# A change to a kernel

A Trainium2 kernel in Tile for eight cores. Each change is traced through the code before it is run; then its result is given, and at the end why.

## The inputs

From the reference program:

~~~python
kernel_name = 'mk_xattn_ffn_d1_seqx_r4_634a4f'
~~~

The reference program's inputs, by name, type and shape, before any split over the cores:

~~~text
x: bfloat16 [8, 256, 512]
ctx_2048: bfloat16 [8, 256, 512]
L0_xattn_time_decay: bfloat16 [512]
L0_xattn_time_first: bfloat16 [512]
L0_ffn_gate_weight: bfloat16 [64, 512]
L0_ffn_Wg: bfloat16 [64, 352, 512]
L0_ffn_Wu: bfloat16 [64, 352, 512]
L0_ffn_Wd: bfloat16 [64, 512, 352]
L0_ffn_Sg: bfloat16 [704, 512]
L0_ffn_Su: bfloat16 [704, 512]
L0_ffn_Sd: bfloat16 [512, 704]
~~~

## The kernel

This version passes the check below.

~~~python
import numpy as np
from concourse import mybir
import concourse.bass as bass
from concourse.kernels.custom_comms.mesh import tile_mesh_einops_device
from concourse.libnrt import PhysicalAddress
from concourse.replica_groups import get_dma_mask_from_physical, logical_to_physical_core_id
bf = mybir.dt.bfloat16
f32 = mybir.dt.float32
i32 = mybir.dt.int32
u32 = mybir.dt.uint32
A = mybir.AluOpType
AF = mybir.ActivationFunctionType
AX = mybir.AxisListType
E8 = ("core_a", "core_b", "hbm")
RG = [list(range(8))]
NEG = -1e38
NT = 2048
DUM = 192
WKV_ORDER = (
        "kk1G kk2V kk0G P2V s2V P0V kk3G f2r2A s0G P3V dm2V P1V dr2A f22A f1r0V dm0V f1r2A d22A de2A s3G s1V B2V f2r0A n2a2G "
        "d20A dr0A dm3V f20A de0A dm1V ev2G f12A As2V dr1A d23A ev0G As0V de1A d21A f10A B0V f1r1A n2a0G den2G dn22V ev1V ev3G "
        "ln2A f11A ex2A dr3A f2r1A t10V t12G n2b2G de3A den0V f21A B1V *19 dn20G f1r3A ln0A n2c2G As1V den1V x12V f13A n2b0G ex0A "
        "f2r3A n2a1G B3V dn21V As3V den3V t11G f23A n2c0G ln1A n2b1V x10V t13V ex1A n2c1V x1b2A dn23G n2a3G x1l2V x11G x1b0A "
        "x1b1G mm2P *1 x1l1G n2b3V x1l0V mm0P *1 ln3A ex3A n2c3V x13V mm1P *1 x1b3V x1l3V mm3P "
)
def input_shard_spec():
    return {
        "x": (E8, None, None),
        "ctx_2048": (E8, None, None),
        "L0_ffn_Wg": (E8, None, None),
        "L0_ffn_Wu": (E8, None, None),
        "L0_ffn_Wd": (E8, None, None),
    }
def _const_table():
    r = np.arange(128)
    R, e, h = r // 16, (r // 2) % 8, r % 2
    j = 2 * R + h
    mprev = ((e[:, None] == e[None, :]) & (j[:, None] < j[None, :])).astype(np.float32)
    esel = (e[:, None] == np.arange(8)[None, :]).astype(np.float32)
    cols = np.stack([e * 4096.0, np.where(j == 15, (e + 1) * 4096.0, 0.0), h * 8.0 + R], 1)
    q = np.arange(16)
    p = (q[None, :] % 2) * 96 + r[:, None]
    m191 = (p == 191).astype(np.float32)
    sdum = np.where(m191 > 0, NT + DUM - 1, 0)
    return np.concatenate([mprev, esel, cols, p, m191, sdum, 1 - m191], 1).astype(np.float32)
def kernel(tc, ins, outs):
    nc = tc.nc
    x, ctx = ins["x"], ins["ctx_2048"]
    Wg, Wu, Wd = ins["L0_ffn_Wg"], ins["L0_ffn_Wu"], ins["L0_ffn_Wd"]
    Sg, Su, Sd = ins["L0_ffn_Sg"], ins["L0_ffn_Su"], ins["L0_ffn_Sd"]
    gate, td, tf = ins["L0_ffn_gate_weight"], ins["L0_xattn_time_decay"], ins["L0_xattn_time_first"]
    out = outs[0]
    V, S, G, PE = nc.vector, nc.scalar, nc.gpsimd, nc.tensor
    with (
        tc.tile_pool(name="c", bufs=1) as cp,
        tc.tile_pool(name="w", bufs=1) as wp,
        tc.tile_pool(name="dram", bufs=1, space=bass.MemoryType.DRAM) as dp,
        tc.tile_pool(name="ps", bufs=1, space=bass.MemoryType.PSUM) as pp,
        tc.tile_pool(name="r", bufs=2) as rp,
    ):
        kpc = tc.tile_pool(name="k", bufs=1)
        kp = kpc.__enter__()
        def ps(tag, bufs, shape, dt=f32):
            return pp.tile(shape, dt, tag=tag, bufs=bufs, name=f"ps{tag}")
        def after(later, earlier):
            tc.add_manual_dep(later if isinstance(later, mybir.Instruction) else later.ins, earlier.ins.name,
                              mybir.DependencyInfo(mybir.DependencyClass.NoSync, mybir.DependencyReason.DATA), reason="queue order")
        def exchange(out_ap, in_ap, stream, behind=None, trail=None, sizes=None, **pattern):
            with tc.collective(replica_groups=RG, shared_outs=[out_ap], sems=1, stream=stream) as cc:
                if behind is not None:
                    after(cc.barrier_signals[0], behind)
                inc = cc.remote_dma_broadcast_einops(out_ap, in_ap, remote_sem=cc.sems[0], sizes=sizes, **pattern)
                if trail is not None:
                    after(cc.triggers[-1], trail)
                cc.wait_inc(cc.sems[0], inc, acquire=[out_ap])
            return cc.triggers[-1]
        class Line:
            def __init__(self):
                self.last = None
            def __call__(self, i):
                if self.last is not None:
                    after(i, self.last)
                self.last = i
                return i
        class Queue:
            gate = last = None
            def group(self):
                self.gate = self.last
            def _put(self, i):
                if self.gate is not None:
                    after(i, self.gate)
                self.last = i
                return i
            def matmul(self, *a, **k):
                return self._put(nc.tensor.matmul(*a, **k))
            def transpose(self, *a, **k):
                return self._put(nc.tensor.transpose(*a, **k))
        PQ = Queue()
        PA = lambda shape, dt=f32: ps("A", 3, shape, dt)
        PT = lambda shape, dt=f32: ps("T", 1, shape, dt)
        PL = lambda shape, dt=f32: ps("L", 2, shape, dt)
        PO = lambda shape, dt=f32: ps("O", 2, shape, dt)
        S.preload_act_table_set("natural_log_exp_and_others")
        xT = cp.tile([128, 4, 256], bf, name="xT")
        vT = cp.tile([128, 4, 256], bf, name="vT")
        gTb = cp.tile([128, 4, 64], bf, name="gTb")
        nc.sync.dma_start_transpose(out=xT[:], in_=x[0, :, :])
        nc.sync.dma_start_transpose(out=vT[:], in_=ctx[0, :, :])
        nc.sync.dma_start_transpose(out=gTb[:], in_=gate[:, :])
        wu8 = cp.tile([8, 128], bf, name="wu8")
        S.dma_start(out=wu8[0:4, :], in_=td.rearrange("(k p) -> k p", p=128))
        S.dma_start(out=wu8[4:8, :], in_=tf.rearrange("(k p) -> k p", p=128))
        tab = nc.inline_tensor(_const_table(), name="xconst")
        NCOL = 128 + 8 + 3 + 64
        ct = cp.tile([128, NCOL], f32, name="ct")
        S.dma_start(out=ct[:], in_=tab[:, :])
        esel, ecol = ct[:, 128:136], ct[:, 136:139]
        pcon, m191, sdum, n191 = (ct[0:96, 139 + 16 * i:155 + 16 * i] for i in range(4))
        ones = cp.tile([128, 128], bf, name="ones")
        V.memset(ones[:], 1.0)
        onem = cp.tile([128, 128], bf, name="onem")
        V.memset(onem[:], 1.0 / 512)
        ident = cp.tile([128, 128], bf, name="ident")
        G.affine_select(out=ident[:], in_=ones[:], compare_op=A.is_equal, fill=0.0, base=0, pattern=[[-1, 128]], channel_multiplier=1)
        triu = cp.tile([128, 128], bf, name="triu")
        G.affine_select(out=triu[:], in_=ones[:], compare_op=A.is_ge, fill=0.0, base=0, pattern=[[1, 128]], channel_multiplier=-1)
        rho = cp.tile([128, 8, 192], f32, name="rho")
        G.iota(rho[:], pattern=[[4096, 8], [1, 192]], base=0, channel_multiplier=0, allow_small_or_imprecise_dtypes=True)
        mprev = cp.tile([128, 128], bf, name="mprev")
        G.tensor_copy(out=mprev[:], in_=ct[:, 0:128])
        eselb = cp.tile([128, 8], bf, name="eselb")
        G.tensor_copy(out=eselb[:], in_=esel)
        epsT = cp.tile([128, 1], f32, name="epsT")
        V.memset(epsT[:], 1e-5)
        yp = dp.tile([NT + DUM, 512], bf, name="yp")
        old = dp.tile([8, 512], bf, name="old")
        hd = dp.tile([NT + DUM, 512], bf, name="hd")
        sgT = wp.tile([128, 4, 704], bf, name="sgT")
        suT = wp.tile([128, 4, 704], bf, name="suT")
        sdT = wp.tile([128, 6, 512], bf, name="sdT")
        nc.sync.dma_start_transpose(out=sgT[:], in_=Sg[:, :])
        nc.sync.dma_start_transpose(out=suT[:], in_=Su[:, :])
        nc.sync.dma_start_transpose(out=sdT[:, 0:5, :], in_=Sd[:, 0:640])
        nc.sync.dma_start_transpose(out=sdT[:, 5:6, :], in_=Sd[:, 576:704])
        wgT = [wp.tile([128, 4, 2, 352], bf, name=f"wg{e}") for e in range(4)]
        wuT = [wp.tile([128, 4, 2, 352], bf, name=f"wu{e}") for e in range(4)]
        wdT = [wp.tile([128, 3, 2, 512], bf, name=f"wd{e}") for e in range(4)]
        load_q = Line()
        def load(send, behind=None):
            i = load_q(send())
            if behind is not None:
                tc.add_manual_dep(i.ins, behind.ins.name, mybir.DependencyInfo(mybir.DependencyClass.Sync, mybir.DependencyReason.DATA), reason="order of the DMA queue")
        def pair(i, parts=1):
            sends = []
            for w, W in ((wgT[i], Wg), (wuT[i], Wu)):
                n = 2 // parts
                for e in range(0, 2, n):
                    sends.append((w[:, :, e:e + n, :], W[2 * i + e:2 * i + e + n].rearrange("e m c -> (e m) c")))
            es = slice(2 * i, 2 * i + 2)
            wd = Wd[es].rearrange("e c m -> (e c) m")
            sends += [(wdT[i][:, 0:2], wd[:, 0:256]), (wdT[i][:, 2:3], wd[:, 224:352])]
            return [(lambda dst=dst, src=src: nc.sync.dma_start_transpose(out=dst.rearrange("p k e m -> p k (e m)"), in_=src)) for dst, src in sends]
        zt = cp.tile([128, 1024], bf, name="zt")
        V.memset(zt[:], 0.0)
        dummy = lambda d: lambda: nc.sync.dma_start(out=d[NT:NT + DUM, :].rearrange("(p k) c -> p (k c)", p=96), in_=zt[0:96, :])
        zero = lambda i: lambda: nc.sync.dma_start(out=yp[i * 256:(i + 1) * 256, :].rearrange("(p k) c -> p (k c)", p=128), in_=zt[:])
        for send in pair(0) + [dummy(hd)] + pair(1)[0:1]:
            load(send)
        vq, sq_, gq, pq = Line(), Line(), Line(), Line()
        kk = kp.tile([128, 4, 256], f32, name="kk")
        xc = kp.tile([128, 4, 256], f32, name="xc")
        sq = kp.tile([128, 4, 256], bf, name="sq")
        rs = kp.tile([128, 256], f32, name="rs")
        mp = PA([128, 256])
        for k in range(4):
            pq(PE.matmul(mp[:], lhsT=onem[:], rhs=xT[:, k, :], start=(k == 0), stop=(k == 3)))
        wups = PL([128, 8], bf)
        pq(PE.transpose(wups[:], wu8[:], ident[0:8, 0:8]))
        wu = cp.tile([128, 8], f32, name="wu")
        nw = cp.tile([128, 4], f32, name="nw")
        nu = cp.tile([128, 4], f32, name="nu")
        gmp = PL([128, 64])
        for k in range(4):
            pq(PE.matmul(gmp[:], lhsT=onem[:], rhs=gTb[:, k, :], start=(k == 0), stop=(k == 3)))
        vp = PA([128, 256])
        for k in range(4):
            vq(V.tensor_tensor(out=xc[:, k, :], in0=xT[:, k, :], in1=mp[:], op=A.subtract))
            sq_(S.activation(out=sq[:, k, :], in_=xc[:, k, :], func=AF.Square))
            pq(PE.matmul(vp[:], lhsT=onem[:], rhs=sq[:, k, :], start=(k == 0), stop=(k == 3)))
        gc = kp.tile([128, 4, 64], f32, name="gc")
        vq(V.tensor_tensor(out=gc[:], in0=gTb[:], in1=gmp[:].unsqueeze(1).to_broadcast([128, 4, 64]), op=A.subtract))
        ghi = cp.tile([128, 4, 64], bf, name="ghi")
        gq(G.tensor_copy(out=ghi[:], in_=gc[:]))
        glo = cp.tile([128, 4, 64], bf, name="glo")
        gq(G.tensor_tensor(out=glo[:], in0=gc[:], in1=ghi[:], op=A.subtract))
        sq_(S.activation(out=wu[:, 4:8], in_=wups[:, 4:8], func=AF.Copy))
        sq_(S.activation(out=nw[:], in_=wups[:, 0:4], func=AF.Exp))
        sq_(S.activation(out=nu[:], in_=wups[:, 4:8], func=AF.Copy, scale=-1.0))
        sq_(S.activation(out=wu[:, 0:4], in_=nw[:], func=AF.Copy, scale=-1.0))
        sq_(S.activation(out=rs[:], in_=vp[:], func=AF.Ln, bias=epsT[:]))
        sq_(S.activation(out=rs[:], in_=rs[:], func=AF.Exp, scale=-0.5))
        Pp = kp.tile([128, 4, 257], f32, name="Pp")
        Ap = kp.tile([128, 4, 257], f32, name="Ap")
        Bp = kp.tile([128, 4, 257], f32, name="Bp")
        G.memset(Pp[:, :, 0:1], NEG)
        G.memset(Ap[:, :, 0:1], 0.0)
        G.memset(Bp[:, :, 0:1], 0.0)
        x1 = kp.tile([128, 4, 256], f32, name="x1")
        x1b = cp.tile([128, 4, 256], bf, name="x1b")
        x1l = kp.tile([128, 4, 256], bf, name="x1l")
        lgp = PA([128, 2, 64])
        mp2 = PA([128, 256])
        names = ("dec", "d2", "e1", "e2", "ev")
        tmps = [{nm: kp.tile([128, 256], f32, name=f"w{nm}{c}")[:] for nm in names} for c in range(4)]
        for c in range(4):
            tmps[c]["s"] = tmps[c]["n2"] = kk[:, c, :]
            tmps[c]["den"] = xc[:, c, :]
        chunks_done = []
        def stage(op, c, eng):
            t = tmps[c]
            nw_c, u_c, nu_c, w_c = nw[:, c:c + 1], wu[:, 4 + c:5 + c], nu[:, c:c + 1], wu[:, c:c + 1]
            P0, A0, B0 = Pp[:, c, 0:256], Ap[:, c, 0:256], Bp[:, c, 0:256]
            vc = vT[:, c, :]
            E = {"V": V, "A": S, "G": G, "P": PE}[eng]
            def relu(out, bias, flip, flip_bias):
                if eng == "A":
                    return S.activation(out=out, in_=t["s"], func=AF.Relu, bias=flip_bias if flip else bias, scale=-1.0 if flip else 1.0)
                return V.tensor_scalar(out=out, in0=t["s"], scalar1=bias, scalar2=0.0, op0=A.add, op1=A.min if flip else A.max)
            def tt(out, a, b, o):
                return E.tensor_tensor(out=out, in0=a, in1=b, op=o)
            def ex(out, a, scale):
                return S.activation(out=out, in_=a, func=AF.Exp, scale=scale)
            if op == "kk":
                return tt(kk[:, c, :], xc[:, c, :], rs[:], A.mult)
            if op == "P":
                return V.tensor_tensor_scan(out=Pp[:, c, 1:257], data0=w_c.to_broadcast([128, 256]), data1=kk[:, c, :], initial=NEG, op0=A.add, op1=A.max)
            if op == "s":
                return tt(t["s"], kk[:, c, :], P0, A.subtract)
            if op == "dr":
                return relu(t["dec"], nw_c, False, None)
            if op == "de":
                return ex(t["dec"], t["dec"], -1.0)
            if op == "dm":
                return E.tensor_scalar(out=t["d2"], in0=t["s"], scalar1=nw_c, scalar2=0.0, op0=A.add, op1=A.min)
            if op == "d2":
                return ex(t["d2"], t["d2"], 1.0)
            if op == "f1r":
                return relu(t["e1"], u_c, False, None)
            if op == "f1":
                return ex(t["e1"], t["e1"], -1.0)
            if op == "f2r":
                t["flip"] = eng == "A"
                return relu(t["e2"], u_c, True, nu_c)
            if op == "f2":
                return ex(t["e2"], t["e2"], -1.0 if t["flip"] else 1.0)
            if op == "B":
                return V.tensor_tensor_scan(out=Bp[:, c, 1:257], data0=t["dec"], data1=t["d2"], initial=0.0, op0=A.mult, op1=A.add)
            if op == "ev":
                return tt(t["ev"], t["d2"], vc, A.mult)
            if op == "As":
                return V.tensor_tensor_scan(out=Ap[:, c, 1:257], data0=t["dec"], data1=t["ev"], initial=0.0, op0=A.mult, op1=A.add)
            if op == "den":
                return tt(t["den"], t["e1"], B0, A.mult)
            if op == "dn2":
                return tt(t["den"], t["den"], t["e2"], A.add)
            if op == "ln":
                return S.activation(out=t["den"], in_=t["den"], func=AF.Ln)
            if op == "ex":
                return ex(t["den"], t["den"], -1.0)
            if op == "n2a":
                return tt(t["n2"], t["e2"], vc, A.mult)
            if op == "t1":
                return tt(t["ev"], t["e1"], A0, A.mult)
            if op == "n2b":
                return tt(t["n2"], t["n2"], t["ev"], A.add)
            if op == "n2c":
                return tt(t["n2"], t["n2"], t["den"], A.mult)
            if op == "x1":
                return tt(x1[:, c, :], t["n2"], xT[:, c, :], A.add)
            if op == "x1b":
                return S.activation(out=x1b[:, c, :], in_=x1[:, c, :], func=AF.Copy) if eng == "A" else E.tensor_copy(out=x1b[:, c, :], in_=x1[:, c, :])
            if op == "x1l":
                return tt(x1l[:, c, :], x1[:, c, :], x1b[:, c, :], A.subtract)
            first, last = not chunks_done, len(chunks_done) == 3
            chunks_done.append(c)
            pq(PE.matmul(mp2[:], lhsT=onem[:], rhs=x1b[:, c, :], start=first, stop=last))
            for a, b in ((x1b, ghi), (x1b, glo), (x1l, ghi)):
                for tt_ in range(2):
                    i = pq(PE.matmul(lgp[:, tt_, :], lhsT=a[:, c, tt_ * 128:(tt_ + 1) * 128], rhs=b[:, c, :],
                                     start=(first and b is ghi and a is x1b and tt_ == 0), stop=(last and a is x1l and tt_ == 1)))
            return i
        lines = {"V": vq, "A": sq_, "G": gq, "P": pq}
        warm_ps = PL([64, 256])
        def warm(n):
            for _ in range(n):
                i = pq(PE.matmul(warm_ps[:], lhsT=ident[:, 0:64], rhs=zt[:, 0:256], start=True, stop=True))
                yield i
        for word in WKV_ORDER.split():
            if word[0] == "*":
                behind = vq.last.ins.name
                for i in warm(int(word[1:])):
                    tc.add_manual_dep(i.ins, behind, mybir.DependencyInfo(mybir.DependencyClass.Sync, mybir.DependencyReason.DATA), reason="in time with the scan")
                continue
            lines[word[-1]](stage(word[:-2], int(word[-2]), word[-1]))
        wkv_pool = gq.last
        xb2 = cp.tile([128, 4, 256], bf, name="xb2")
        vtp = PL([128, 2])
        tps = [PO([128, 512], bf), PT([128, 512], bf)]
        for k in range(4):
            vq(V.tensor_tensor(out=xb2[:, k, :], in0=x1[:, k, :], in1=mp2[:], op=A.subtract))
            sq_(S.activation(out=sq[:, k, :], in_=xb2[:, k, :], func=AF.Square))
        for what, k in (("turn", 0), ("turn", 1), ("var", 0), ("turn", 2), ("var", 1), ("turn", 3), ("var", 2), ("var", 3)):
            for t in range(2):
                if what == "turn":
                    pq(PE.transpose(tps[t][:, k * 128:(k + 1) * 128], xb2[:, k, t * 128:(t + 1) * 128], ident[:]))
                else:
                    pq(PE.matmul(vtp[:, t:t + 1], lhsT=sq[:, k, t * 128:(t + 1) * 128], rhs=onem[:, 0:1], start=(k == 0 and t == 0), stop=(k == 3 and t == 1)))
            if what == "turn" and k < 2:
                for _ in warm(1):
                    pass
        rst = cp.tile([128, 2], f32, name="rst")
        sq_(S.activation(out=rst[:], in_=vtp[:], func=AF.Ln, bias=epsT[:]))
        sq_(S.activation(out=rst[:], in_=rst[:], func=AF.Exp, scale=-0.5))
        PQ.last = pq.last
        shs = {}
        def shared_mm(which, t, half, pool):
            PQ.group()
            ps_ = pool([128, 352])
            for k in range(4):
                PQ.matmul(ps_[:], lhsT=xb2[:, k, t * 128:(t + 1) * 128], rhs=(sgT, suT)[which][:, k, half * 352:(half + 1) * 352], start=(k == 0), stop=(k == 3))
            shs[which, t, half] = ps_
        shared_mm(0, 0, 0, PA)
        shared_mm(1, 0, 0, PA)
        gm = kp.tile([128, 2, 8], f32, name="gm")
        vq(V.tensor_reduce(out=gm[:].rearrange("p t g -> p (t g)"), in_=lgp[:].rearrange("p t (g e) -> p (t g) e", e=8), axis=AX.X, op=A.max))
        g8 = kp.tile([128, 2, 8], f32, name="g8")
        for t in range(2):
            vq(V.max(out=g8[:, t, :], in_=gm[:, t, :]))
        pen = kp.tile([128, 2, 8], f32, name="pen")
        vq(V.tensor_tensor(out=pen[:], in0=gm[:], in1=g8[:, :, 2:3].to_broadcast([128, 2, 8]), op=A.is_ge))
        vq(V.tensor_scalar(out=pen[:], in0=pen[:], scalar1=-1.0, scalar2=1e30, op0=A.add, op1=A.mult))
        ml = kp.tile([128, 2, 64], f32, name="ml")
        vq(V.tensor_tensor(out=ml[:].rearrange("p t (g e) -> p (t g) e", e=8), in0=lgp[:].rearrange("p t (g e) -> p (t g) e", e=8),
                           in1=pen[:].rearrange("p t g -> p (t g)").unsqueeze(2).to_broadcast([128, 16, 8]), op=A.add))
        nb = kp.tile([128, 2], f32, name="nb")
        vq(V.scalar_tensor_tensor(out=nb[:], in0=g8[:, :, 0], scalar=-1.0, in1=rst[:], op0=A.mult, op1=A.mult))
        m8 = kp.tile([128, 2, 8], f32, name="m8")
        for t in range(2):
            vq(V.max(out=m8[:, t, :], in_=ml[:, t, :]))
        sel = kp.tile([128, 2, 64], bf, name="sel")
        vq(V.tensor_tensor(out=sel[:], in0=ml[:], in1=m8[:, :, 5:6].to_broadcast([128, 2, 64]), op=A.is_ge))
        ex = kp.tile([128, 2, 64], f32, name="ex")
        den_s = kp.tile([128, 2], f32, name="den_s")
        for t in range(2):
            sq_(S.activation(out=ex[:, t, :], in_=lgp[:, t, :], func=AF.Exp, scale=rst[:, t:t + 1], bias=nb[:, t:t + 1], accum_out=den_s[:, t:t + 1]))
        htok = cp.tile([128, 2, 512], bf, name="htok")
        for t in range(2):
            vq(V.tensor_scalar(out=htok[:, t, :], in0=tps[t][:], scalar1=rst[:, t:t + 1], scalar2=None, op0=A.mult))
        vq(V.reciprocal(out=den_s[:], in_=den_s[:]))
        wsel = kp.tile([128, 2, 64], bf, name="wsel")
        for t in range(2):
            vq(V.scalar_tensor_tensor(out=wsel[:, t, :], in0=ex[:, t, :], scalar=den_s[:, t:t + 1], in1=sel[:, t, :], op0=A.mult, op1=A.mult))
        LW = cp.tile([64, 2, 256], bf, name="LW")
        lwp = [PO([64, 256]), warm_ps]
        PQ.group()
        for t in range(2):
            PQ.matmul(lwp[t][:, 0:128], lhsT=sel[:, t, :], rhs=triu[:], start=True, stop=True)
        shared_mm(0, 0, 1, PA)
        PQ.group()
        for t in range(2):
            PQ.matmul(lwp[t][:, 128:256], lhsT=wsel[:, t, :], rhs=ident[:], start=True, stop=True)
        shared_mm(1, 0, 1, PL)
        for t in range(2):
            vq(V.tensor_copy(out=LW[:, t, :], in_=lwp[t][:]))
        last_exp = sq_.last
        X = cp.tile([128, 260], bf, name="X")
        hdv = hd[0:NT, :].rearrange("(k R p) f -> k R p f", R=8, k=2)
        sent = exchange(hdv[0], htok[:, 0, :], "h", behind=wkv_pool, repeat="R p f -> S R p f")
        sent = exchange(X[:, 0:256], LW[:], "w", behind=wkv_pool, trail=sent, rearrange="R (S e) h f -> S (R e h) f")
        sent = exchange(hdv[1], htok[:, 1, :], "g", behind=wkv_pool, trail=sent, repeat="R p f -> S R p f")
        kpc.__exit__(None, None, None)
        lpc = tc.tile_pool(name="late", bufs=1, reuse_waits="tile")
        lt = lpc.__enter__()
        sact = cp.tile([128, 6, 256], bf, name="sact")
        base = cp.tile([128, 2, 512], f32, name="base")
        ats = [rp.tile([128, 704], bf, name="at") for _ in range(2)]
        def shared_gate(t, half):
            sg = rp.tile([128, 352], bf, name="sg")
            after(S.activation(out=sg[:], in_=shs[0, t, half][:], func=AF.Silu, scale=rst[:, t:t + 1]), last_exp)
            V.scalar_tensor_tensor(out=ats[t][:, half * 352:(half + 1) * 352], in0=shs[1, t, half][:], scalar=rst[:, t:t + 1], in1=sg[:], op0=A.mult, op1=A.mult)
        def shared_turn(t):
            PQ.group()
            ps_ = PT([128, 6, 128], bf)
            for c in range(6):
                m0 = c * 128 if c < 5 else 576
                PQ.transpose(ps_[:, c, :], ats[t][:, m0:m0 + 128], ident[:])
            S.activation(out=sact[:, :, t * 128:(t + 1) * 128], in_=ps_[:], func=AF.Copy)
        outs_ps = {}
        def shared_out(t, cs=range(6)):
            PQ.group()
            if 0 in cs:
                outs_ps[t] = PO([128, 512])
            o = outs_ps[t]
            tok = slice(t * 128, (t + 1) * 128)
            for c in cs:
                lo = 64 if c == 5 else 0
                PQ.matmul(o[:], lhsT=sact[lo:128, c, tok], rhs=sdT[lo:128, c, :], start=(c == 0), stop=False)
            if 5 in cs:
                for k in range(4):
                    PQ.matmul(o[:, k * 128:(k + 1) * 128], lhsT=x1b[:, k, tok], rhs=ident[:], start=False, stop=(k == 3))
                S.activation(out=base[:, t, :], in_=o[:], func=AF.Copy)
        shared_gate(0, 0)
        shared_gate(0, 1)
        shared_mm(0, 1, 0, PA)
        shared_mm(1, 1, 0, PA)
        shared_gate(1, 0)
        shared_turn(0)
        cnt = cp.tile([128, 1], f32, name="cnt")
        V.tensor_copy(out=cnt[:], in_=X[:, 127:128])
        cps = PL([128, 16])
        PQ.group()
        PQ.matmul(cps[:, 0:1], lhsT=mprev[:], rhs=X[:, 127:128], start=True, stop=True)
        PQ.matmul(cps[:, 8:16], lhsT=X[:, 127:128].to_broadcast([128, 128]), rhs=eselb[:], start=True, stop=True)
        shared_mm(0, 1, 1, PA)
        shared_mm(1, 1, 1, PA)
        shared_gate(1, 1)
        ab = cp.tile([128, 2], f32, name="ab")
        V.tensor_tensor(out=ab[:, 0:1], in0=cps[:, 0:1], in1=ecol[:, 0:1], op=A.add)
        V.tensor_scalar(out=ab[:, 1:2], in0=ab[:, 0:1], scalar1=cnt[:], scalar2=ecol[:, 1:2], op0=A.add, op1=A.max)
        nem = cp.tile([128, 8], f32, name="nem")
        V.tensor_scalar(out=nem[:], in0=cps[:, 8:16], scalar1=-1.0, scalar2=191.0, op0=A.add, op1=A.max)
        V.scalar_tensor_tensor(out=rho[:, :, 191], in0=nem[:], scalar=-191.0, in1=rho[:, :, 191], op0=A.add, op1=A.add)
        V.tensor_scalar(out=X[:, 256:257], in0=cps[:, 0:1], scalar1=-1.0, scalar2=None, op0=A.mult)
        V.scalar_tensor_tensor(out=X[:, 257:258], in0=cps[:, 0:1], scalar=-1.0, in1=X[:, 256:257], op0=A.mult, op1=A.subtract)
        G.tensor_copy(out=X[:, 258:259], in_=ecol[:, 2:3])
        oh = cp.tile([128, 8, 192], bf, name="oh")
        tokf = cp.tile([96, 16], f32, name="tokf")
        wsl = cp.tile([96, 16], f32, name="wsl")
        pl = cp.tile([96, 16], f32, name="pl")
        idg = cp.tile([96, 16], i32, name="idg")
        ids = cp.tile([96, 16], i32, name="ids")
        tmp = cp.tile([96, 16], f32, name="tmp")
        chain, m01s = [], []
        def finish(steps):
            for _ in steps:
                pass
        def lists(e0, e1, PS=PL):
            es, gs, n = slice(e0, e1), slice(2 * e0, 2 * e1), e1 - e0
            qs = range(2 * e0, 2 * e1)
            ga = rp.tile([128, 2, 192], bf, name="ga")
            first = V.tensor_scalar(out=ga[:, 0:n, :], in0=rho[:, es, :], scalar1=ab[:, 0:1], scalar2=None, op0=A.is_ge)
            if chain:
                after(first, chain[-1])
            chain.append(first)
            hot = V.scalar_tensor_tensor(out=oh[:, es, :], in0=rho[:, es, :], scalar=ab[:, 1:2], in1=ga[:, 0:n, :], op0=A.is_lt, op1=A.mult)
            chain.append(hot)
            if m01s:
                after(hot, m01s[-1])
            yield
            lhs = lambda q: oh[:, q // 2, (q % 2) * 96:(q % 2) * 96 + 96]
            sp = PS([96, 4, 4])
            PQ.group()
            for i, q in enumerate(qs):
                PQ.matmul(sp[:, i, 0:3], lhsT=lhs(q), rhs=X[:, 256:259], start=True, stop=True)
            found = V.scalar_tensor_tensor(out=pl[:, gs], in0=sp[:, 0:2 * n, 0], scalar=1.0, in1=pst[:, gs], op0=A.add, op1=A.add)
            after(found, chain[-1])
            V.tensor_tensor(out=pl[:, gs], in0=pl[:, gs], in1=sp[:, 0:2 * n, 1], op=A.add)
            V.tensor_scalar(out=tokf[:, gs], in0=sp[:, 0:2 * n, 2], scalar1=128.0, scalar2=None, op0=A.mult)
            lps = []
            for q0 in range(2 * e0, 2 * e1, 2):
                if q0 > 2 * e0:
                    yield
                    PQ.group()
                lp = PL([96, 2, 256])
                lw = rp.tile([96, 2, 128], f32, name="lw")
                for i in range(2):
                    PQ.matmul(lp[:, i, :], lhsT=lhs(q0 + i), rhs=X[:, 0:256], start=True, stop=True)
                for i in range(2):
                    qc = slice(q0 + i, q0 + i + 1)
                    j1 = rp.tile([96, 128], bf, name="j1")
                    V.tensor_scalar(out=j1[:], in0=lp[:, i, 0:128], scalar1=pl[:, qc], scalar2=0.0, op0=A.is_lt, op1=A.add, accum_out=tmp[:, qc])
                S.activation(out=lw[:], in_=lp[:, :, 128:256], func=AF.Copy)
                lps.append((q0, lp, lw))
            V.tensor_tensor(out=tokf[:, gs], in0=tokf[:, gs], in1=tmp[:, gs], op=A.add)
            V.scalar_tensor_tensor(out=tmp[:, gs], in0=tokf[:, gs], scalar=float(NT), in1=pcon[:, gs], op0=A.is_ge, op1=A.mult)
            found = V.tensor_tensor(out=idg[:, gs], in0=tokf[:, gs], in1=tmp[:, gs], op=A.add)
            chain.append(found)
            after(V.tensor_tensor(out=tokf[:, gs], in0=tokf[:, gs], in1=tmp[:, gs], op=A.add), found)
            for q0, lp, lw in lps:
                yield
                found = chain[-1]
                for i in range(2):
                    qc = slice(q0 + i, q0 + i + 1)
                    j2 = rp.tile([96, 128], bf, name="j2")
                    weigh = V.scalar_tensor_tensor(out=j2[:], in0=lp[:, i, 0:128], scalar=pl[:, qc], in1=lw[:, i, :], op0=A.is_equal, op1=A.mult, accum_out=wsl[:, qc])
                    after(weigh, found)
                chain.append(weigh)
            V.tensor_tensor(out=wsl[:, gs], in0=wsl[:, gs], in1=m191[:, gs], op=A.max)
            V.tensor_tensor(out=tmp[:, gs], in0=tokf[:, gs], in1=n191[:, gs], op=A.mult)
            V.tensor_tensor(out=ids[:, gs], in0=tmp[:, gs], in1=sdum[:, gs], op=A.add)
            yield
        l0, l1 = lists(0, 1, PO), lists(1, 2, PO)
        next(l0)
        pst = cp.tile([96, 16], f32, name="pst")
        V.tensor_tensor(out=pst[:].rearrange("p (e h) -> p e h", h=2), in0=m191.rearrange("p (e h) -> p e h", h=2),
                        in1=nem[0:96, :].unsqueeze(2).to_broadcast([96, 8, 2]), op=A.mult)
        pst_op = V.tensor_tensor(out=pst[:], in0=pst[:], in1=pcon, op=A.max)
        thr = cp.tile([128, 1], f32, name="thr")
        thr_op = V.tensor_scalar(out=thr[:], in0=cps[:, 0:1], scalar1=-1.0, scalar2=192.0, op0=A.mult, op1=A.add)
        after(pst_op, chain[-1])
        after(thr_op, chain[-1])
        next(l0)
        shared_out(0, range(0, 3))
        next(l1)
        next(l1)
        shared_turn(1)
        shared_out(0, range(3, 6))
        shared_out(1, range(0, 3))
        gts, bts = {}, {}
        def gather(e, behind=None):
            gts[e] = []
            for q in (2 * e, 2 * e + 1):
                gt = rp.tile([96, 512], bf, name="gt", bufs=8)
                got = G.indirect_dma_start(out=gt[:], out_offset=None, in_=hd[:, :],
                                           in_offset=bass.IndirectOffsetOnAxis(ap=idg[:, q:q + 1].bitcast(u32), axis=0))
                if behind is not None:
                    after(got, behind)
                gts[e].append(gt)
            return got
        def turn(e, behind=None, halves=(0, 1)):
            PQ.group()
            cs = slice(halves[0] * 96, halves[-1] * 96 + 96)
            bt_ps = PT([128, 4, 192], bf)
            for hh in halves:
                for k in range(4):
                    PQ.transpose(bt_ps[:, k, hh * 96:(hh + 1) * 96], gts[e][hh][:, k * 128:(k + 1) * 128], ident[0:96, 0:96])
            if e not in bts:
                bts[e] = rp.tile([128, 4, 192], bf, name="bt")
            if 1 <= e <= 4 or e == 0 and halves == (0,):
                S.activation(out=bts[e][:, :, cs], in_=bt_ps[:, :, cs], func=AF.Copy)
                return
            copy = V.tensor_copy(out=bts[e][:, :, cs], in_=bt_ps[:, :, cs])
            if behind is not None:
                after(copy, behind)
            chain.append(copy)
        def up(e, halves=(0, 1), between=None):
            wg, wu_ = (w[e // 2][:, :, e % 2, :] for w in (wgT, wuT))
            bt, n = bts[e], 96 * len(halves)
            cs = slice(halves[0] * 96, halves[0] * 96 + n)
            act, sgl = (rp.tile([128, 3, 192], bf, name=name)[:, :, 0:n] for name in ("act", "sgl"))
            PQ.group()
            g01, u01, gu2 = PA([128, 2, n]), PA([128, 2, n]), PA([128, 2, n])
            for dst, wt in ((g01, wg), (u01, wu_)):
                for c in range(2):
                    for k in range(4):
                        PQ.matmul(dst[:, c, :], lhsT=wt[:, k, c * 128:(c + 1) * 128], rhs=bt[:, k, cs], start=(k == 0), stop=(k == 3))
            S.activation(out=sgl[:, 0:2, :], in_=g01[:], func=AF.Silu)
            m01s.append(V.tensor_tensor(out=act[:, 0:2, :], in0=u01[:], in1=sgl[:, 0:2, :], op=A.mult))
            if between is not None:
                between()
                PQ.group()
            for i, wt in enumerate((wg, wu_)):
                for k in range(4):
                    PQ.matmul(gu2[:, i, :], lhsT=wt[:, k, 224:352], rhs=bt[:, k, cs], start=(k == 0), stop=(k == 3))
            S.activation(out=sgl[:, 2, :], in_=gu2[:, 0, :], func=AF.Silu)
            gated = V.tensor_tensor(out=act[:, 2, :], in0=gu2[:, 1, :], in1=sgl[:, 2, :], op=A.mult)
            for hh in halves:
                acts[e, hh] = (act, (hh - halves[0]) * 96)
            return gated
        def down(e, hh):
            wd = wdT[e // 2][:, :, e % 2, :]
            q = 2 * e + hh
            act, h0 = acts.pop((e, hh))
            hs = slice(h0, h0 + 96)
            ot = rp.tile([96, 512], bf, name="ot", bufs=6)
            ca = 512 if e < 6 else 288
            for cs, pool in ((slice(0, ca), PO), (slice(ca, 512), PL)):
                if cs.start == 512:
                    continue
                o = pool([96, 512])
                PQ.group()
                PQ.matmul(o[:, cs], lhsT=act[:, 0, hs], rhs=wd[:, 0, cs], start=True, stop=False)
                PQ.matmul(o[:, cs], lhsT=act[0:96, 1, hs], rhs=wd[0:96, 1, cs], start=False, stop=False)
                PQ.matmul(o[:, cs], lhsT=act[:, 2, hs], rhs=wd[:, 2, cs], start=False, stop=True)
                if cs.start == 0:
                    S.activation(out=ot[:, cs], in_=o[:, cs], func=AF.Copy, scale=wsl[:, q:q + 1])
                else:
                    V.tensor_scalar(out=ot[:, cs], in0=o[:, cs], scalar1=wsl[:, q:q + 1], scalar2=None, op0=A.mult)
                yield
            if hh == 1:
                nc.sync.dma_start(out=old[e:e + 1, :], in_=ot[95:96, :])
            sc = G.indirect_dma_start(out=yp[:, :], out_offset=bass.IndirectOffsetOnAxis(ap=ids[:, q:q + 1].bitcast(u32), axis=0),
                                      in_=ot[:], in_offset=None, compute_op=A.add)
            if hh == 1:
                tc.declare_no_dep(sc.ins, scs[2 * e].ins, reason="the two halves of one expert's slots hold distinct rows")
            for p in (scs[2 * e - 2:2 * e] if e else ()):
                tc.add_manual_dep(sc.ins, p.ins.name, mybir.DependencyInfo(mybir.DependencyClass.Sync, mybir.DependencyReason.DATA),
                                  reason="the experts' rows add up one expert after the other")
            scs.append(sc)
            PQ.group()
        acts, scs = {}, []
        every = [lt.tile([128, 7, 256], bf, name=f"every{i}") for i in range(4)]
        mark = cp.tile([1, 4], f32, name="mark")
        late_loads = {0: [zero(i) for i in range(4)], 1: [zero(i) for i in range(4, 8)] + [dummy(yp)], 3: pair(1, 2)[2:] + pair(2, 2) + pair(3, 2)}
        marked = [None]
        def fetch(e):
            got = gather(e, marked[0])
            marked[0] = G.memset(mark[:, e:e + 1], 0.0)
            after(marked[0], got)
            for send in late_loads.get(e, ()):
                load(send, marked[0])
        fetch(0)
        fetch(1)
        turn(0, halves=(0,))
        shared_out(1, range(3, 6))
        turn(0, chain[-1], halves=(1,))
        l23 = lists(2, 4, PT)
        for e in range(6):
            if e == 0:
                up(0, (0,))
                next(l23)
                gated = up(0, (1,))
                finish(l0)
                next(l23)
            else:
                if e in (1, 3):
                    ls = lists(e + 3, e + 5)
                    next(ls)
                gated = up(e)
                chain.append(gated)
                if e == 1:
                    finish(l23)
                if e in (2, 4):
                    finish(ls)
            turn(e + 1, gated)
            if e in (1, 3):
                next(ls)
            if 1 < e:
                gather(e + 2, scs[-1])
            finish(down(e, 0))
            if e == 0:
                finish(l1)
                next(l23)
                fetch(2)
                fetch(3)
            finish(down(e, 1))
            if e in (1, 3):
                next(ls)
        late = scs[-1]
        for e in (6, 7):
            gated = up(e, (0,))
            if e == 6:
                turn(7, gated)
            early = down(e, 0)
            up(e, (1,), between=lambda: next(early))
            finish(early)
            finish(down(e, 1))
        th = cp.tile([64, 2], f32, name="th")
        exchange(th[:], thr[:], "w", behind=late, sizes={"h": 2, "e": 8}, rearrange="G (S e h) f -> S (G e) (h f)")
        ovf = cp.tile([64, 2, 128], bf, name="ovf")
        for t in range(2):
            V.scalar_tensor_tensor(out=ovf[:, t, :], in0=LW[:, t, 0:128], scalar=th[:, t:t + 1], in1=LW[:, t, 128:256], op0=A.is_ge, op1=A.mult)
        ypv = yp[0:NT, :].rearrange("(k S p) (h c) -> k h S p c", S=8, k=2, h=2)
        ov = out.rearrange("r (k p) (h c) -> k h p r c", p=128, h=2)
        ol = cp.tile([64, 512], bf, name="ol")
        ys = [lt.tile([128, 8, 256], bf, name=f"ys{i}") for i in range(4)]
        idle_ps = PA([128, 512])
        PQ.group()
        for _ in range(22):
            PQ.matmul(idle_ps[:], lhsT=ident[:], rhs=zt[:, 0:512], start=True, stop=True)
        PQ.group()
        fin = [cp.tile([128, 256], bf, name=f"fin{i}") for i in range(4)]
        with tc.collective(replica_groups=RG, shared_outs=[ol[:]] + [t[:] for t in ys + every], sems=10, stream="y") as cc:
            after(cc.barrier_signals[0], late)
            part, done, home, sent = cc.sems[0:4], cc.sems[4], cc.sems[5:9], cc.sems[9]
            def send(i):
                return cc.remote_dma_broadcast_einops(ys[i][:], ypv[i // 2, i % 2], remote_sem=part[i], local_sem=done, rearrange="R S p c -> S p R c")
            inc_ol = cc.remote_dma_broadcast_einops(ol[:], old[:, :], remote_sem=part[0], local_sem=done, repeat="R e c -> S (R e) c")
            incs = [send(i) for i in range(3)]
            for i in range(4):
                if i == 1:
                    incs.append(send(3))
                if i == 0:
                    cc.wait_inc(part[0], inc_ol + incs[0], acquire=[ol[:], ys[0][:]])
                else:
                    cc.wait_inc(part[i], incs[i], acquire=[ys[i][:]])
                t, h = i // 2, i % 2
                cs = slice(h * 256, (h + 1) * 256)
                o = PO([128, 256])
                for r in range(8):
                    PQ.matmul(o[:], lhsT=ident[:], rhs=ys[i][:, r, :], start=(r == 0), stop=False)
                PQ.matmul(o[:], lhsT=ovf[:, t, :], rhs=ol[:, cs], start=False, stop=True)
                V.tensor_tensor(out=fin[i][:], in0=o[:], in1=base[:, t, cs], op=A.add)
                for arm in tc.SwitchCoreId([mybir.EngineType.Pool]):
                    me = arm.logical % 8
                    phys = lambda r: logical_to_physical_core_id(arm.logical - me + r, arm.node_id_4)
                    root = phys(0)
                    pa = PhysicalAddress.from_phys(root, node_id=arm.node_id_4)
                    if me:
                        mask = get_dma_mask_from_physical(arm.pa.phys, root)
                        cc.remote_dma(every[i][:, me - 1, :], fin[i][:], remote_sem=home[i], local_sem=sent, pid=pa.pnc, routing_id=pa.rid,
                                      dma_engine_mask=mask)
                        if i == 3:
                            cc.wait_inc(sent, 4 * bin(mask).count("1"), acquire_for_writing=[f[:] for f in fin], block_collective=True)
                    else:
                        n = sum(bin(get_dma_mask_from_physical(phys(r), root)).count("1") for r in range(1, 8))
                        cc.wait_inc(home[i], n, acquire=[every[i][:]])
            cc.wait_inc(done, 5 * nc.gpsimd.remote_dma_broadcast_local_sem_inc, acquire_for_writing=[old[:, :], yp[0:NT, :]], block_collective=True)
        with tc.If(nc.sync.partition_id() == 0):
            own = lambda i: nc.sync.dma_start(out=ov[i // 2, i % 2][:, 0, :], in_=fin[i][:])
            rest = lambda i: nc.sync.dma_start(out=ov[i // 2, i % 2][:, 1:8, :], in_=every[i][:])
            for store, i in ((own, 0), (own, 1), (rest, 0), (own, 2), (rest, 1), (own, 3), (rest, 2), (rest, 3)):
                store(i)
        lpc.__exit__(None, None, None)
~~~

## The check

Each version is built for the chip and then run in the instruction-level simulator with its race detector on. The run must end, and the outputs must be finite and agree with the reference within bounds. A version can fail by a data race, a semaphore race, a deadlock, NaN or inf, wrong values, a read of memory that it has not written, or a refusal by the build. The simulator fills memory that was never written with NaN and refuses most reads of bytes that still belong to an earlier tile. Tile gives a tile its slot at its first write; tiles of one tag take their slots in the order in which the code first writes them, while other ready work may be reordered; a deadlock over slots is found when the kernel is built.

## Change 1, to the kernel above

~~~diff
--- before.py
+++ after.py
@@ -384,10 +384,13 @@
         sact = cp.tile([128, 6, 256], bf, name="sact")
         base = cp.tile([128, 2, 512], f32, name="base")
         ats = [rp.tile([128, 704], bf, name="at") for _ in range(2)]
-        def shared_gate(t, half):
+        def shared_gate(t, half, behind=None):
             sg = rp.tile([128, 352], bf, name="sg")
             after(S.activation(out=sg[:], in_=shs[0, t, half][:], func=AF.Silu, scale=rst[:, t:t + 1]), last_exp)
-            V.scalar_tensor_tensor(out=ats[t][:, half * 352:(half + 1) * 352], in0=shs[1, t, half][:], scalar=rst[:, t:t + 1], in1=sg[:], op0=A.mult, op1=A.mult)
+            gated = V.scalar_tensor_tensor(out=ats[t][:, half * 352:(half + 1) * 352], in0=shs[1, t, half][:], scalar=rst[:, t:t + 1], in1=sg[:], op0=A.mult, op1=A.mult)
+            if behind is not None:
+                after(gated, behind)
+            return gated
         def shared_turn(t):
             PQ.group()
             ps_ = PT([128, 6, 128], bf)
@@ -416,14 +419,15 @@
         shared_gate(1, 0)
         shared_turn(0)
         cnt = cp.tile([128, 1], f32, name="cnt")
-        V.tensor_copy(out=cnt[:], in_=X[:, 127:128])
+        counted = V.tensor_copy(out=cnt[:], in_=X[:, 127:128])
+        for i in range(3):
+            load(zero(i), counted)
         cps = PL([128, 16])
         PQ.group()
         PQ.matmul(cps[:, 0:1], lhsT=mprev[:], rhs=X[:, 127:128], start=True, stop=True)
         PQ.matmul(cps[:, 8:16], lhsT=X[:, 127:128].to_broadcast([128, 128]), rhs=eselb[:], start=True, stop=True)
         shared_mm(0, 1, 1, PA)
         shared_mm(1, 1, 1, PA)
-        shared_gate(1, 1)
         ab = cp.tile([128, 2], f32, name="ab")
         V.tensor_tensor(out=ab[:, 0:1], in0=cps[:, 0:1], in1=ecol[:, 0:1], op=A.add)
         V.tensor_scalar(out=ab[:, 1:2], in0=ab[:, 0:1], scalar1=cnt[:], scalar2=ecol[:, 1:2], op0=A.add, op1=A.max)
@@ -505,17 +509,26 @@
         V.tensor_tensor(out=pst[:].rearrange("p (e h) -> p e h", h=2), in0=m191.rearrange("p (e h) -> p e h", h=2),
                         in1=nem[0:96, :].unsqueeze(2).to_broadcast([96, 8, 2]), op=A.mult)
         pst_op = V.tensor_tensor(out=pst[:], in0=pst[:], in1=pcon, op=A.max)
-        thr = cp.tile([128, 1], f32, name="thr")
-        thr_op = V.tensor_scalar(out=thr[:], in0=cps[:, 0:1], scalar1=-1.0, scalar2=192.0, op0=A.mult, op1=A.add)
         after(pst_op, chain[-1])
-        after(thr_op, chain[-1])
+        next(l1)
         next(l0)
         shared_out(0, range(0, 3))
         next(l1)
-        next(l1)
+        chain.append(shared_gate(1, 1, chain[-1]))
+        thr = cp.tile([128, 1], f32, name="thr")
+        thr_op = V.tensor_scalar(out=thr[:], in0=cps[:, 0:1], scalar1=-1.0, scalar2=192.0, op0=A.mult, op1=A.add)
+        after(thr_op, chain[-1])
         shared_turn(1)
         shared_out(0, range(3, 6))
+        l23 = lists(2, 4, PT)
+        next(l23)
+        finish(l0)
         shared_out(1, range(0, 3))
+        next(l23)
+        finish(l1)
+        next(l23)
+        shared_out(1, range(3, 6))
+        finish(l23)
         gts, bts = {}, {}
         def gather(e, behind=None):
             gts[e] = []
@@ -536,7 +549,7 @@
                     PQ.transpose(bt_ps[:, k, hh * 96:(hh + 1) * 96], gts[e][hh][:, k * 128:(k + 1) * 128], ident[0:96, 0:96])
             if e not in bts:
                 bts[e] = rp.tile([128, 4, 192], bf, name="bt")
-            if 1 <= e <= 4 or e == 0 and halves == (0,):
+            if 1 <= e <= 4 or e == 0:
                 S.activation(out=bts[e][:, :, cs], in_=bt_ps[:, :, cs], func=AF.Copy)
                 return
             copy = V.tensor_copy(out=bts[e][:, :, cs], in_=bt_ps[:, :, cs])
@@ -601,7 +614,7 @@
         acts, scs = {}, []
         every = [lt.tile([128, 7, 256], bf, name=f"every{i}") for i in range(4)]
         mark = cp.tile([1, 4], f32, name="mark")
-        late_loads = {0: [zero(i) for i in range(4)], 1: [zero(i) for i in range(4, 8)] + [dummy(yp)], 3: pair(1, 2)[2:] + pair(2, 2) + pair(3, 2)}
+        late_loads = {1: [zero(i) for i in range(3, 8)] + [dummy(yp)], 3: pair(1, 2)[2:] + pair(2, 2) + pair(3, 2)}
         marked = [None]
         def fetch(e):
             got = gather(e, marked[0])
@@ -609,27 +622,19 @@
             after(marked[0], got)
             for send in late_loads.get(e, ()):
                 load(send, marked[0])
-        fetch(0)
-        fetch(1)
+        for e in range(4):
+            fetch(e)
         turn(0, halves=(0,))
-        shared_out(1, range(3, 6))
-        turn(0, chain[-1], halves=(1,))
-        l23 = lists(2, 4, PT)
         for e in range(6):
             if e == 0:
-                up(0, (0,))
-                next(l23)
+                up(0, (0,), between=lambda: turn(0, halves=(1,)))
                 gated = up(0, (1,))
-                finish(l0)
-                next(l23)
             else:
                 if e in (1, 3):
                     ls = lists(e + 3, e + 5)
                     next(ls)
                 gated = up(e)
                 chain.append(gated)
-                if e == 1:
-                    finish(l23)
                 if e in (2, 4):
                     finish(ls)
             turn(e + 1, gated)
@@ -638,11 +643,6 @@
             if 1 < e:
                 gather(e + 2, scs[-1])
             finish(down(e, 0))
-            if e == 0:
-                finish(l1)
-                next(l23)
-                fetch(2)
-                fetch(3)
             finish(down(e, 1))
             if e in (1, 3):
                 next(ls)
~~~

### Trace

**Step 1. The diff, hunk by hunk.**
- `shared_gate` gains `behind` and returns its Vector write `gated`, which reads the PSUM tiles `shs[0/1, t, half]` and writes `ats[t]`.
- After `cnt`, three `zero(i)` loads (i = 0..2) go out behind `counted`; they write rows 0..767 of `yp`. `shared_gate(1, 1)` leaves this spot.
- In the list section, the first `next(l1)` moves before the second `next(l0)`. `shared_gate(1, 1, chain[-1])` and `thr_op` (a reader of `cps`, tag L) move behind the second `next(l1)`. `l23` is created earlier, and l0, l1 and l23 are all finished here. Tags touched include ga, lw, j1, j2, sg (2 slots each), PSUM A (3), L (2), O (2), T (1).
- `turn(0)` copies both halves on Scalar.
- `late_loads` has key 0 removed, and key 1 starts at `zero(3)`.
- Fetches 0..3 run together; `turn(0, halves=(1,))` becomes the `between` of `up(0, (0,))`; the old finish/next/fetch calls are removed from the loop.

**Step 2. `shared_gate` and its operands.** The new `after(gated, behind)` joins two Vector instructions. Operands and shapes are unchanged: two PSUM-or-SBUF inputs where only `shs[1, t, half]` is PSUM, with `sg` in SBUF. The returned value has `.ins`, which `after` reads. Nothing illegal is found in the operands.

**Step 3. Zeroing of `yp`.** Do all 2048 rows still get zeros? Each `zero(i)` covers 256 rows. The early loop writes i = 0, 1, 2, and `[zero(i) for i in range(3, 8)]` writes 3..7 plus `dummy(yp)`. The union is 0..7, without a gap. `zt` is filled by `V.memset(zt[:], 0.0)` long before. Scatter accumulation into `yp` comes later in program order, so the tile dependency tracks it. Closed.

**Step 4. Names before use.** Moving `next(l1)` up runs only the part before its first `yield`: `ga`, `first`, `hot`. It needs `rho`, `ab` and `chain`, all present. `pst` is first read in the second part of l0, after `pst_op` is written. `thr` is read only in the last `exchange`. `late_loads.get(e, ())` tolerates the missing key 0. All are bound in time.

**Step 5. The generator calls by hand.** `lists(0, 1, PO)` has one `q0`, so its segments are: (a) `first`, `hot`; (b) `sp`, `lp`, `j1`, `lw`, then `idg`, pausing at the `yield` in `for q0, lp, lw in lps`; (c) the `weigh` pair and `ids`. The new order gives:
- l0(a): chain ends at hot0.
- l1(a): first1 after hot0; chain ends at hot1.
- l0(b): lp0 from `PL`; chain ends at idg0.
- `shared_out(0, range(0, 3))`.
- l1(b): lp1 from `PL`; chain ends at idg1.
- `chain.append(shared_gate(1, 1, chain[-1]))`: gated11 after idg1; chain ends at gated11.
- `after(thr_op, chain[-1])`: thr_op after gated11.
- l23(a): first23 after gated11; hot23 reads the `ga` that first23 writes.
- `finish(l0)`, segment (c): `found = chain[-1]` is now hot23, so weigh0 comes after hot23.

**Step 6. Tag L slots.** `PL = lambda ...: ps("L", 2, shape, dt)` gives two slots. L tiles in order of first write: `wups`, `gmp`, `warm_ps`, `vtp`, `shs[1, 0, 1]`, `cps`, lp0, lp1. Nothing else takes L between `cps` and lp1: `sp0` and `sp1` use `PO`, `shared_out` uses `PO`, and `shared_mm(0, 1, 1, PA)` and `shared_mm(1, 1, 1, PA)` use A.

`cps` takes one slot. lp0 can take the other once `shared_gate(0, 1)` has read `shs[1, 0, 1]`. lp1 then needs either `cps` or lp0 to be released. Is either released without lp1?

**Step 7. Release of `cps`.** Its readers are the two `ab` inputs in effect (`ab[:, 0:1]`), `nem`, `X[:, 256:257]`, `X[:, 257:258]`, and `thr_op` with `in0=cps[:, 0:1]`. A tile is released only after all its accessors. `thr_op` follows gated11, which follows idg1. idg1 is `V.tensor_tensor(out=idg[:, gs], in0=tokf[:, gs], in1=tmp[:, gs])`, and that `tokf` had `tmp` added to it from `accum_out=tmp[:, qc]` of `j1`, whose input is `lp[:, i, 0:128]`. For l1 that is lp1. So `cps` is freed only after lp1 has been written and read.

One correction in wording: `ab[:, 1:2]` reads `ab`, not `cps`, so there is one `ab` reader of `cps`. The dependency on `thr_op` is unaffected.

**Step 8. Release of lp0.** Its readers are `j1`, the `lw` copy, and weigh0 (`in0=lp[:, i, 0:128]` in segment (c)). weigh0 follows hot23, which needs first23, which follows gated11, which follows idg1. That too needs lp1. Could the scheduler reorder weigh0 to run earlier? `after(weigh, found)` is an explicit edge to hot23, so it cannot. Could lp0 and lp1 swap? Tiles of one tag are first written in code order, and `cps` would still hold the other slot in any case. A swap would not help either, as idg1 precedes in the chain only after idg0's results are no prerequisite for a free second slot.

The last sentence is muddled. The plain fact is that lp0 is first in code order, so a swap is excluded.

**Step 9. The old order as a comparison.** Formerly `after(thr_op, chain[-1])` ran when the chain ended at hot0, ahead of l0(b). `cps` could then be released before lp1 was needed, and lp1 took its slot. The move behind `chain.append(shared_gate(1, 1, chain[-1]))` removes that release. The cycle is: lp1's matmul → slot of `cps` → `thr_op` → gated11 → idg1 → lp1; the alternative slot goes lp0 → weigh0 → hot23 → gated11 → idg1 → lp1. The edges are NoSync, but they still bind the scheduler's order.

**Step 10. Remaining places, briefly.** O: `sp0`, `outs_ps[0]`, `sp1`; `sp0` frees after l0(b), so `sp1` gets a slot. T: `shared_turn(1)`, then l23's `sp`, then `turn(0)`, each short-lived. `gt` has `bufs=8`, which is exactly four fetches of two. Both halves of `bts[0]` are written before `up(0, (1,))` reads its half. None of these adds an earlier fault.

**Step 11. Weighing.** The L cycle holds on every schedule, because both slot holders wait on an instruction that needs the third tile. It should be found while the kernel is built, before any data moves. The forecast is a deadlock over the PSUM tag L slots.

Verdict before the run: it deadlocks (chance of passing: 4 in 100).

### Result

The version deadlocked.

~~~text
concourse.bass_interp.DeadlockException: Deadlock detected!
Tile psL_607 (needed by I-609, InstMatmult from kernel.py::95) is waiting for a slot of tag 'L' of pool 'ps' (bufs=2); all of that tag's slots are held by psL_540, psL_584.
If the tiles on a line above must be live at the same time, raise bufs= for their tag or give some of them another tag.
Core 0, ins I-610, InstMatmult from kernel.py::95 deadlocked waiting for instruction I-609, InstMatmult from kernel.py::95 to start in instruction I-610
Core 0, ins I-612, InstTensorScalarPtr from kernel.py::485 deadlocked waiting for instruction I-610, InstMatmult from kernel.py::95 to complete in instruction I-612
Core 0, ins I-612, InstTensorScalarPtr from kernel.py::485 deadlocked waiting for instruction I-609, InstMatmult from kernel.py::95 to complete in instruction I-612
Core 0, ins I-614, InstTensorScalarPtr from kernel.py::485 deadlocked waiting for instruction I-612, InstTensorScalarPtr from kernel.py::485 to start in instruction I-614
Core 0, ins I-615, InstActivation from kernel.py::486 deadlocked waiting for instruction I-610, InstMatmult from kernel.py::95 to complete in instruction I-615
Core 0, ins I-615, InstActivation from kernel.py::486 deadlocked waiting for instruction I-612, InstTensorScalarPtr from kernel.py::485 to complete in instruction I-615
Core 0, ins I-615, InstActivation from kernel.py::486 deadlocked waiting for instruction I-614, InstTensorScalarPtr from kernel.py::485 to complete in instruction I-615
Core 0, ins I-615, InstActivation from kernel.py::486 deadlocked wai
~~~

## Trying a fix

Steps 6 to 9 found this fault. Tile psL_607, needed by I-609, is lp1; holders psL_540 and psL_584 are `cps` and lp0. A repair must free `cps` without lp1, so `thr_op` returns behind hot0; `shared_gate(1, 1, chain[-1])` and the early list calls stay.

~~~diff
--- before.py
+++ after.py
@@ -510,5 +510,8 @@
                         in1=nem[0:96, :].unsqueeze(2).to_broadcast([96, 8, 2]), op=A.mult)
         pst_op = V.tensor_tensor(out=pst[:], in0=pst[:], in1=pcon, op=A.max)
+        thr = cp.tile([128, 1], f32, name="thr")
+        thr_op = V.tensor_scalar(out=thr[:], in0=cps[:, 0:1], scalar1=-1.0, scalar2=192.0, op0=A.mult, op1=A.add)
         after(pst_op, chain[-1])
+        after(thr_op, chain[-1])
         next(l1)
         next(l0)
@@ -516,7 +519,4 @@
         next(l1)
         chain.append(shared_gate(1, 1, chain[-1]))
-        thr = cp.tile([128, 1], f32, name="thr")
-        thr_op = V.tensor_scalar(out=thr[:], in0=cps[:, 0:1], scalar1=-1.0, scalar2=192.0, op0=A.mult, op1=A.add)
-        after(thr_op, chain[-1])
         shared_turn(1)
         shared_out(0, range(3, 6))
~~~

All readers of `cps` now run without lp1, so lp1 takes its slot and idg1, gated11, hot23 and weigh0 can follow. The first tile L of l23 then takes lp0's slot after weigh0, and the second takes lp1's after weigh1. Tags O and T stay within two slots and one, `gt` within eight. The remaining risk is a second fault in the regrouped fetches or the early zeroing that the deadlock hid; the count finds none. Chance of passing: 86 in 100.

The patched version passed the check.

The run confirms that the patched version builds and passes, so tag L no longer locks and no second fault shows; it was not run on a chip. The patch cures the fault and adds no new kind of order: it gives up only the move of `thr_op`. By the code, `thr_op` just after `shared_out(0, range(0, 3))`, behind `l0`'s `idg`, would also free `cps` in time; that place was not run. The try's "A repair must free `cps` without lp1" is too strict: freeing lp0 without lp1 would break the cycle as well, for instance with `finish(l0)` called before the second `next(l1)`; that was not run either.

## Why change 1 failed

A slot is released only after all accessors of its tile, and an ordering-only edge holds an accessor back as firmly as data does. The rule comes from how Tile gives out slots and orders the work. Before the change, `after(thr_op, chain[-1])` was called while the chain ended at `l0`'s `hot`, so no reader of `cps` stood behind work that needed a later tile of tag L.

On a chip. The build stops while the instructions are being ordered, so no program exists and nothing reaches a chip.

The trace in hindsight. The forecast was right, and by the real cause. Steps 7 and 8 decided it.

Step 1 is false where `gated` "reads the PSUM tiles `shs[0/1, t, half]`": it reads `shs[1, t, half]` and `sg`, while the Silu activation reads `shs[0, t, half]`; step 2 has it right. Step 7's "two `ab` inputs in effect" is one, as the step itself corrects; with `nem`, the two `X` columns and `thr_op`, `cps` has five readers. Step 8's reason for "A swap would not help either" was dropped there as muddled, but the statement holds: `l1`'s `pl` op is ordered after `l0`'s `idg`, so `l1`'s `j1` needs `l0`'s `lp` first.

Step 10 raised no second fault, and the patched version passes with those places unchanged.

To carry over. When an instruction that reads or writes a tile is moved behind an ordering chain, list for each slot of that tile's tag the holder's remaining accessors and what each is ordered after; if every holder waits on work that needs the next tile of the tag, the scheduler cannot proceed.
